# A change to a kernel

A Trainium2 kernel in Tile for eight cores. Each change is traced through the code before it is run; then its result is given, and at the end why.

## The reference

~~~python
import numpy as np
import jax
import jax.numpy as jnp
def _softmax(x, axis=-1):
    return jax.nn.softmax(x, axis=axis)
def _gelu(x):
    return jax.nn.gelu(x, approximate=True)
def _silu(x):
    return jax.nn.silu(x)
def _sigmoid(x):
    return jax.nn.sigmoid(x)
def _layernorm(x, axis=-1, eps=1e-05):
    m = jnp.mean(x, axis=axis, keepdims=True)
    v = jnp.var(x, axis=axis, keepdims=True)
    return (x - m) / jnp.sqrt(v + eps)
def _scatter_add(tgt, idx, src, axis=0):
    return tgt.at[idx].add(src)
def _segment_sum(src, seg, n):
    return jax.ops.segment_sum(src, seg, n)
kernel_name = 'mk_seq_preln_d1_jaxref_r8_99ad74'
def setup_float32(seed: int=0):
    np.random.seed(seed)
    _w = jnp.asarray
    def _L0_attn_setup():
        import jax, jax.numpy as jnp
        import numpy as np
        import math
        HIDDEN = 512
        NUM_HEADS = 32
        HEAD_DIM = HIDDEN // NUM_HEADS
        SCALE = 1.0 / HEAD_DIM
        def _alibi_slopes(n_heads: int) -> np.ndarray:
            cp2 = 2 ** math.floor(math.log2(n_heads))
            base = 2 ** (-2 ** (-(math.log2(cp2) - 3)))
            slopes = base ** np.arange(1, cp2 + 1, dtype=np.float32)
            if cp2 != n_heads:
                extra_base = 2 ** (-2 ** (-(math.log2(2 * cp2) - 3)))
                n_rem = min(cp2, n_heads - cp2)
                extra = extra_base ** np.arange(1, 1 + 2 * n_rem, 2, dtype=np.float32)
                slopes = np.concatenate([slopes, extra])
            return slopes.astype(np.float32)
        key = jax.random.key(0)
        k1, k2, k3, k4, k5 = jax.random.split(key, 5)
        B, S = (2, 256)
        return {'hidden_states': jax.random.normal(k1, (B, S, HIDDEN), dtype=jnp.float32), 'w_attn': jax.random.normal(k2, (HIDDEN, 3 * HIDDEN), dtype=jnp.float32) * 0.02, 'b_attn': jnp.zeros((3 * HIDDEN,), dtype=jnp.float32), 'w_proj': jax.random.normal(k3, (HIDDEN, HIDDEN), dtype=jnp.float32) * 0.02, 'b_proj': jnp.zeros((HIDDEN,), dtype=jnp.float32)}
    _L0_attn_in = _L0_attn_setup()
    def _L0_ffn_setup():
        import jax, jax.numpy as jnp
        import numpy as np
        HIDDEN = 512
        INTER = 1376
        key = jax.random.key(0)
        k0, k1, k2, k3 = jax.random.split(key, 4)
        scale_h = 1.0 / np.sqrt(HIDDEN)
        scale_i = 1.0 / np.sqrt(INTER)
        return {'x': jax.random.normal(k0, (4, 32, HIDDEN), dtype=jnp.float32), 'w_gate': jax.random.normal(k1, (INTER, HIDDEN), dtype=jnp.float32) * scale_h, 'w_up': jax.random.normal(k2, (INTER, HIDDEN), dtype=jnp.float32) * scale_h, 'w_down': jax.random.normal(k3, (HIDDEN, INTER), dtype=jnp.float32) * scale_i}
    _L0_ffn_in = _L0_ffn_setup()
    _d = {'L0_attn_hidden_states': _L0_attn_in['hidden_states'], 'L0_attn_w_attn': _L0_attn_in['w_attn'], 'L0_attn_b_attn': _L0_attn_in['b_attn'], 'L0_attn_w_proj': _L0_attn_in['w_proj'], 'L0_attn_b_proj': _L0_attn_in['b_proj'], 'L0_ffn_w_gate': _L0_ffn_in['w_gate'], 'L0_ffn_w_up': _L0_ffn_in['w_up'], 'L0_ffn_w_down': _L0_ffn_in['w_down']}
    _x0 = _d['L0_attn_hidden_states']
    _d['L0_attn_hidden_states'] = jax.random.normal(jax.random.fold_in(jax.random.key(0), 1), (4, 512, 512), dtype=_x0.dtype)
    del _x0
    return _d
def reference_float32(L0_attn_hidden_states, L0_attn_w_attn, L0_attn_b_attn, L0_attn_w_proj, L0_attn_b_proj, L0_ffn_w_gate, L0_ffn_w_up, L0_ffn_w_down):
    def _L0_attn_ref(hidden_states, w_attn, b_attn, w_proj, b_proj):
        import jax, jax.numpy as jnp
        import numpy as np
        import math
        HIDDEN = 512
        NUM_HEADS = 32
        HEAD_DIM = HIDDEN // NUM_HEADS
        SCALE = 1.0 / HEAD_DIM
        def _alibi_slopes(n_heads: int) -> np.ndarray:
            cp2 = 2 ** math.floor(math.log2(n_heads))
            base = 2 ** (-2 ** (-(math.log2(cp2) - 3)))
            slopes = base ** np.arange(1, cp2 + 1, dtype=np.float32)
            if cp2 != n_heads:
                extra_base = 2 ** (-2 ** (-(math.log2(2 * cp2) - 3)))
                n_rem = min(cp2, n_heads - cp2)
                extra = extra_base ** np.arange(1, 1 + 2 * n_rem, 2, dtype=np.float32)
                slopes = np.concatenate([slopes, extra])
            return slopes.astype(np.float32)
        B, S, _ = hidden_states.shape
        H, D = (NUM_HEADS, HEAD_DIM)
        qkv = hidden_states @ w_attn + b_attn
        q, k, v = jnp.split(qkv, 3, axis=-1)
        q = q.reshape(B, S, H, D)
        k = k.reshape(B, S, H, D)
        v = v.reshape(B, S, H, D)
        scores = jnp.einsum('bqhd,bkhd->bhqk', q, k) * SCALE
        slopes = jnp.asarray(_alibi_slopes(H))
        pos = jnp.arange(S)
        rel = pos[None, :] - pos[:, None]
        bias = slopes[:, None, None] * rel[None, :, :]
        causal = rel <= 0
        scores = jnp.where(causal[None, None], scores + bias[None], -jnp.inf)
        attn = jax.nn.softmax(scores, axis=-1)
        out = jnp.einsum('bhqk,bkhd->bqhd', attn, v).reshape(B, S, HIDDEN)
        return out @ w_proj + b_proj
    def _L0_ffn_ref(x, w_gate, w_up, w_down):
        import jax, jax.numpy as jnp
        import numpy as np
        HIDDEN = 512
        INTER = 1376
        gate = jax.nn.silu(jnp.einsum('bsh,ih->bsi', x, w_gate))
        up = jnp.einsum('bsh,ih->bsi', x, w_up)
        return jnp.einsum('bsi,hi->bsh', gate * up, w_down)
    x = L0_attn_hidden_states
    x = x + _L0_attn_ref(_layernorm(x, axis=-1), L0_attn_w_attn, L0_attn_b_attn, L0_attn_w_proj, L0_attn_b_proj)
    x = x + _L0_ffn_ref(_layernorm(x, axis=-1), L0_ffn_w_gate, L0_ffn_w_up, L0_ffn_w_down)
    return x
_drawn_inputs = setup_float32
def setup_float32(seed=0):
    import zlib
    import numpy as np
    out = dict(_drawn_inputs(seed))
    spreads = {'L0_attn_b_attn': (0.0, 0.1), 'L0_attn_b_proj': (0.0, 0.1)}
    factors = {}
    for name, (base, spread) in spreads.items():
        noise = np.random.default_rng([zlib.crc32(name.encode()), seed]).standard_normal(out[name].shape)
        drawn = base * np.exp(spread * noise) if base else spread * noise
        out[name] = jnp.asarray(drawn.astype(out[name].dtype))
    for name, factor in factors.items():
        out[name] = (out[name] * factor).astype(out[name].dtype)
    return out
def setup_inputs():
    return {k: jnp.asarray(v).astype(jnp.bfloat16) for k, v in setup_float32(0).items()}
def reference(**inputs):
    out = reference_float32(**{k: v.astype(jnp.float32) for k, v in inputs.items()})
    return jax.tree.map(lambda v: v.astype(jnp.bfloat16), out)
~~~

## The kernel

This version passes the check below.

~~~python
import numpy as np
import ml_dtypes
import concourse.bass as bass
import concourse.tile as tile
from concourse import mybir
from concourse.kernels.custom_comms.operand import get_peer_info
from concourse.libnrt import PhysicalAddress, logical_to_physical_core_id
F32 = mybir.dt.float32
BF16 = mybir.dt.bfloat16
ACT = mybir.ActivationFunctionType
ALU = mybir.AluOpType
PSUM = bass.MemoryType.PSUM
ENG = mybir.EngineType
S, H, NH, HD, P = 512, 512, 32, 16, 128
NL = 16
NIT = 11
VC = 17
LIMIT = 15.0
WIDE = (6, 7, 12, 13, 14, 15, 16, 17, 18, 19)
EPS = 1e-5
GROUP = [list(range(8))]
UNITS = (
    (("full", 0, 0), ("last", 0, 1), ("full", 1, 0)),
    (("full", 0, 0), ("full", 0, 1), ("full", 0, 2), ("last", 0, 3), ("full", 1, 2), ("full", 1, 0), ("full", 1, 1)),
)
def input_shard_spec():
    batch = ("core_a", "core_b")
    return {
        "L0_attn_hidden_states": (batch, None, None),
        "L0_ffn_w_gate": (None, batch),
        "L0_ffn_w_up": (None, batch),
        "L0_ffn_w_down": (batch, None),
    }
def _slopes():
    return ((2.0 ** (-0.25)) ** np.arange(1, NH + 1, dtype=np.float64)).reshape(2, 1, NL)
def _decay_table():
    sl = _slopes()
    p = np.arange(P).reshape(1, P, 1)
    lift = np.maximum(0.0, 127.0 * sl - 43.0)
    tab = np.ones((2, P, 6, NL))
    tab[1, :32, 5, :] = 0.0
    tab[:, :, 0, :] = np.exp(sl * (p - 127) + lift)
    for d in range(1, 4):
        tab[:, :, d, :] = np.exp(-128.0 * d * sl)
    tab[:, :, 4, :] = sl
    return tab.astype(np.float32)
def _rel_table():
    q = np.arange(S).reshape(S, 1)
    k = np.arange(S).reshape(1, S)
    rel = np.where(k <= q, (k - q).astype(np.float64), -1e30)
    return rel.reshape(4, P, S).astype(np.float32)
def _code_tables():
    lam = 64.0
    p = np.arange(P)
    bits = np.stack([(p >> b) & 1 for b in range(7)]).astype(np.float64)
    kc = np.zeros((16, P))
    kc[0:7], kc[7:14], kc[14] = bits, 1.0 - bits, 1.0
    qc = lam * kc
    qc[14] = -7.0 * lam
    rows = np.arange(P)
    k_out = np.zeros((P, 2, 4, P))
    q_out = np.zeros((P, 2, 2, 4, P))
    for r in rows:
        k_out[r] = kc[r % 16]
        q_out[r, :, (r // 16) % 2, :, :] = qc[r % 16]
    return k_out.astype(ml_dtypes.bfloat16), q_out.astype(ml_dtypes.bfloat16)
def _head_blocks():
    m = np.zeros((P, 8), dtype=np.float32)
    for p in range(P):
        m[p, p // 16] = 1.0 / 16.0
    return m.astype(ml_dtypes.bfloat16)
def _head_masks():
    m = np.zeros((P, 2), dtype=np.float32)
    for p in range(P):
        m[p, (p // 16) % 2] = 1.0 / 16.0
    return m
def vidx(d, kt):
    return (0, 4, 7, 9)[d] + kt
def peer(arm, rank):
    dst = PhysicalAddress.from_phys(
        logical_to_physical_core_id(arm.logical - arm.logical % 8 + rank, 0), node_id=arm.pa.node_id
    )
    info = get_peer_info(arm.pa, dst)
    return {"pid": info.peer_pid, "routing_id": info.peer_routing_id, "dma_engine_mask": info.peer_dma_mask}
def lanes(arm, rank):
    return bin(peer(arm, rank)["dma_engine_mask"]).count("1")
def kernel(tc, ins, outs):
    nc = tc.nc
    out = outs[0]
    x = ins["L0_attn_hidden_states"]
    w_attn, b_attn = ins["L0_attn_w_attn"], ins["L0_attn_b_attn"]
    w_proj, b_proj = ins["L0_attn_w_proj"], ins["L0_attn_b_proj"]
    w_gate, w_up, w_down = ins["L0_ffn_w_gate"], ins["L0_ffn_w_up"], ins["L0_ffn_w_down"]
    ident_d = nc.inline_tensor(np.eye(P, dtype=np.float32).astype(ml_dtypes.bfloat16), name="identc")
    hm_d = nc.inline_tensor(_head_masks(), name="hmc")
    decay_d = nc.inline_tensor(_decay_table(), name="decayc")
    blk_d = nc.inline_tensor(_head_blocks(), name="blkc")
    rel_d = nc.inline_tensor(_rel_table(), name="relc")
    kcode, qcode = _code_tables()
    kcode_d = nc.inline_tensor(kcode, name="kcodec")
    qcode_d = nc.inline_tensor(qcode, name="qcodec")
    with (
        tc.tile_pool(name="const", bufs=1) as cp,
        tc.tile_pool(name="work", bufs=2) as wp,
        tc.tile_pool(name="prob", bufs=20) as pp,
        tc.tile_pool(name="psc", bufs=2, space=PSUM) as psc,
        tc.tile_pool(name="psa", bufs=2, space=PSUM) as psa,
        tc.tile_pool(name="psv", bufs=2, space=PSUM) as psv,
    ):
        xt = cp.tile([P, 4, H], BF16, name="xt")
        xv = x[0].rearrange("(t p) h -> t p h", p=P)
        for t in range(4):
            (nc.sync if t % 2 == 0 else nc.scalar).dma_start(out=xt[:, t, :], in_=xv[t])
        ident = cp.tile([P, P], BF16, name="ident")
        nc.scalar.dma_start(out=ident[:], in_=ident_d[:])
        mhalf = cp.tile([P, 2], F32, name="mhalf")
        nc.vector.memset(mhalf[:], -0.5)
        scr = cp.tile([P, 2], F32, name="scr")
        nc.scalar.activation(out=scr[:], in_=mhalf[:], func=ACT.Exp)
        par = nc.sync.snap(nc.sync.partition_id() % 2)
        wq = cp.tile([P, 4, 3, 2 * P], BF16, name="wq")
        wq_v = w_attn.rearrange("(k p) (j two c) -> two p k j c", p=P, j=3, two=2)
        wg_n = cp.tile([P, 6, P], BF16, name="wg_n")
        wu_n = cp.tile([P, 6, P], BF16, name="wu_n")
        wd_n = cp.tile([P, 768], BF16, name="wd_n")
        brow = cp.tile([1, 6, P], BF16, name="brow")
        wtab = cp.tile([P, 6, NL], F32, name="wtab")
        nc.sync.dma_start(
            out=brow[0:1, 0:2, :],
            in_=b_attn[0:H].rearrange("(two i c) -> two i c", two=2, i=2)[bass.ds(par, 1)],
        )
        for j in (0, 1):
            nc.sync.dma_start(out=wq[:, :, j, :], in_=wq_v[bass.ds(par, 1), :, :, j, :].squeeze(0))
        nc.scalar.dma_start(
            out=brow[0:1, 2:6, :].rearrange("p (i h) c -> p i h c", i=2),
            in_=b_attn[2 * H : 3 * H].rearrange("(h i c) -> i h c", h=2, i=2).unsqueeze(0),
        )
        hm = cp.tile([P, 2], F32, name="hm")
        nc.scalar.dma_start(out=hm[:], in_=hm_d[:])
        nc.sync.dma_start(out=wtab[:], in_=decay_d[bass.ds(par, 1)].squeeze(0))
        nc.sync.dma_start(out=wg_n[:], in_=w_gate[bass.ds(par * 608, 768), :].rearrange("(m p) h -> p m h", p=P))
        nc.sync.dma_start(out=wu_n[:], in_=w_up[bass.ds(par * 608, 768), :].rearrange("(m p) h -> p m h", p=P))
        nc.sync.dma_start(out=wq[:, :, 2, :], in_=wq_v[bass.ds(par, 1), :, :, 2, :].squeeze(0))
        nc.sync.dma_start(out=wd_n[:], in_=w_down[:, bass.ds(par * 608, 768)])
        xres = cp.tile([P, 2, H], BF16, name="xres")
        nc.sync.dma_start(
            out=xres[:], in_=x[0].rearrange("(c two p) h -> two p c h", two=2, p=P)[bass.ds(par, 1)].squeeze(0)
        )
        wpj = cp.tile([P, 4, H], BF16, name="wpj")
        nc.sync.dma_start(out=wpj[:], in_=w_proj.rearrange("(k p) h -> p k h", p=P))
        bpr = cp.tile([1, H], BF16, name="bpr")
        nc.sync.dma_start(out=bpr[:], in_=b_proj[:].unsqueeze(0))
        km = cp.tile([P, 2, 4, S], BF16, name="km")
        warm = cp.tile([P, 512], BF16, name="warm")
        nc.vector.memset(warm[:], 0.0)
        nc.gpsimd.memset(km[:, 1].bitcast(F32), 0.0)
        one = cp.tile([1, P], BF16, name="one")
        nc.vector.memset(one[:], 1.0)
        nc.vector.memset(km[:, 0].bitcast(F32), 0.0)
        vp = cp.tile([P, 10, NL, VC], BF16, name="vp")
        blk = cp.tile([P, 8], BF16, name="blk")
        nc.sync.dma_start(out=blk[:], in_=blk_d[:])
        wall = [cp.tile([P, 8, 768], BF16, name=f"wall{j}") for j in range(3)]
        xatt = [cp.tile([P, 2, 2, P], BF16, name=f"xatt{c}") for c in range(2)]
        yall = [cp.tile([P, 8, H], BF16, name="yall0")] + [cp.tile([P, 8, H // 2], BF16, name=f"yall1{h}") for h in range(2)]
        att = [cp.tile([P, 2, 2, P], BF16, name=f"att{c}") for c in range(2)]
        for t in yall[1:]:
            nc.gpsimd.memset(t[:].bitcast(F32), 0.0)
        def stoke(n):
            wu = psa.tile([P, 512], F32, name="wu", tag="acc")
            for _ in range(n):
                nc.tensor.matmul(wu[:], lhsT=warm[:, 0:P], rhs=warm[:], start=True, stop=True)
        xnT = cp.tile([P, 4, S], BF16, name="xnT")
        xst = cp.tile([P, 4, 6], F32, name="xst")
        xmv = cp.tile([P, 4, 2], F32, name="xmv")
        xrs = [cp.tile([P, 2], F32, name=f"xrs{u}") for u in range(2)]
        def stats_x(tt):
            nc.vector.bn_stats(out=xst[:, tt, :], in_=xt[:, tt, :])
        def var_x(u):
            for tt in (2 * u, 2 * u + 1):
                nc.vector.bn_aggr(out=xmv[:, tt, :], in_=xst[:, tt, :])
            nc.vector.tensor_scalar_add(out=xrs[u][:], in0=xmv[:, 2 * u : 2 * u + 2, 1], scalar1=EPS)
        def rstd_x(u):
            nc.gpsimd.tensor_tensor(out=xrs[u][:], in0=xrs[u][:], in1=mhalf[:], op=ALU.pow)
        xn_of = {}
        def norm_x(tt):
            u, t = divmod(tt, 2)
            xn = wp.tile([P, H], BF16, name="xn", tag="xn", bufs=4)
            nc.vector.tensor_scalar(
                out=xn[:], in0=xt[:, tt, :], scalar1=xmv[:, tt, 0:1], scalar2=xrs[u][:, t : t + 1], op0=ALU.subtract,
                op1=ALU.mult,
            )
            xn_of[tt] = xn
        def transpose_x(tts, pool, tag):
            pt = pool.tile([P, len(tts), 4, P], BF16, name="pt", tag=tag)
            for n, tt in enumerate(tts):
                for k in range(4):
                    nc.tensor.transpose(pt[:, n, k, :], xn_of[tt][:, k * P : (k + 1) * P], ident[:])
            return pt
        def transpose_copy(tts, pt, put):
            put(
                out=xnT[:, :, tts[0] * P : (tts[-1] + 1) * P].rearrange("p k (t q) -> p t k q", q=P),
                in_=pt[:],
            )
        qm = cp.tile([P, 2, 2, S], BF16, name="qm")
        kT = cp.tile([P, 2, S], BF16, name="kT")
        peak = cp.tile([P, 2, 2, 2], F32, name="peak")
        def spread(i, u, eng):
            toks = slice(256 * u, 256 * u + 256)
            for g in range(4):
                rows = slice(32 * g, 32 * g + 32)
                eng.tensor_copy(out=km[rows, i, g, toks], in_=kT[rows, i, toks])
        bcol = cp.tile([P, 8], F32, name="bcol")
        def bias_columns():
            pb = psa.tile([P, 6], F32, name="pbc", tag="acc")
            for n in range(6):
                nc.tensor.matmul(pb[:, n : n + 1], lhsT=brow[0:1, n, :], rhs=one[:, 0:1], start=True, stop=True)
            nc.scalar.copy(out=bcol[:, 0:6], in_=pb[:])
            nc.scalar.activation(out=bcol[:, 6:8], in_=pb[:, 0:2], func=ACT.Abs)
        acc = {}
        def proj(j, u, i):
            dst = acc[j, u, i] = (psv, psa)[j].tile([P, 256], F32, name="pqk", tag=("pv", "acc")[j])
            toks = slice(256 * u, 256 * u + 256)
            for k in range(4):
                nc.tensor.matmul(
                    dst[:], lhsT=wq[:, k, j, i * P : (i + 1) * P], rhs=xnT[:, k, toks], start=k == 0, stop=k == 3
                )
        def k_store(u, i):
            nc.scalar.copy(out=kT[:, i, 256 * u : 256 * u + 256], in_=acc[1, u, i][:])
        def q_store(u, i):
            pq = acc[0, u, i]
            nc.vector.scalar_tensor_tensor(
                out=qm[:, i, :, 256 * u : 256 * u + 256],
                in0=pq[:].unsqueeze(1).to_broadcast([P, 2, 256]),
                scalar=bcol[:, i : i + 1],
                in1=hm[:].unsqueeze(2).to_broadcast([P, 2, 256]),
                op0=ALU.add,
                op1=ALU.mult,
            )
            nc.vector.tensor_reduce(
                out=peak[:, u, 0, i : i + 1], in_=pq[:], axis=mybir.AxisListType.X, op=ALU.max,
                apply_absolute_value=True,
            )
        def k_peak(u):
            nc.vector.tensor_reduce(
                out=peak[:, u, 1, :], in_=kT[:, :, 256 * u : 256 * u + 256], axis=mybir.AxisListType.X, op=ALU.max,
                apply_absolute_value=True,
            )
        prod = cp.tile([P, 2, 2], BF16, name="prod")
        def bound_products():
            top = cp.tile([P, 2], F32, name="top")
            nc.vector.tensor_tensor(
                out=peak[:, :, 0, :], in0=peak[:, :, 0, :], in1=bcol[:, 6:8].unsqueeze(1).to_broadcast([P, 2, 2]),
                op=ALU.add,
            )
            nc.vector.tensor_tensor(out=top[:], in0=peak[:, 0, 1, :], in1=peak[:, 1, 1, :], op=ALU.max)
            nc.vector.tensor_tensor(
                out=prod[:], in0=peak[:, :, 0, :], in1=top[:].unsqueeze(1).to_broadcast([P, 2, 2]), op=ALU.mult
            )
        def bound_flag():
            okf = cp.tile([1, 33], F32, name="okf")
            oki = cp.tile([1, 1], mybir.dt.int32, name="oki")
            pb = psa.tile([1, 32], F32, name="pb", tag="acc")
            for n in range(4):
                nc.tensor.matmul(
                    pb[:, 8 * n : 8 * n + 8], lhsT=prod[:, n // 2, n % 2 : n % 2 + 1], rhs=blk[:], start=True, stop=True
                )
            nc.vector.tensor_scalar(
                out=okf[:, 0:32], in0=pb[:], scalar1=LIMIT, scalar2=1.0, op0=ALU.is_le, op1=ALU.min, accum_out=okf[:, 32:33]
            )
            nc.vector.tensor_copy(out=oki[:], in_=okf[:, 32:33])
            return oki
        def v_proj(kt, pool, tag):
            pv = pool.tile([P, 2 * P], F32, name="pvp", tag=tag)
            for k in range(4):
                nc.tensor.matmul(
                    pv[:], lhsT=xnT[:, k, kt * P : (kt + 1) * P], rhs=wq[:, k, 2, :], start=k == 0, stop=k == 3
                )
            return pv
        def v_store(kt, pv):
            nc.vector.tensor_tensor(
                out=vp[:, vidx(0, kt), :, 0:16],
                in0=pv[:].rearrange("p (h d) -> p h d", h=NL),
                in1=wtab[:, 0, :].unsqueeze(2).to_broadcast([P, NL, 16]),
                op=ALU.mult,
            )
        def v_scale(d, kt):
            nc.gpsimd.tensor_tensor(
                out=vp[:, vidx(d, kt), :, :],
                in0=vp[:, vidx(0, kt), :, :],
                in1=wtab[:, d, :].unsqueeze(2).to_broadcast([P, NL, VC]),
                op=ALU.mult,
            )
        mine = [cp.tile([P, 768], BF16, name=f"mine{j}") for j in range(3)]
        def weight_prep(j, pool, tag):
            src = (wg_n, wu_n, wd_n)[j]
            pt = pool.tile([P, 6, P], BF16, name="wt", tag=tag)
            for m in range(6):
                blk = src[:, m, :] if j < 2 else src[:, m * P : (m + 1) * P]
                nc.tensor.transpose(pt[:, m, :], blk, ident[:])
            return pt
        def weight_copy(j, pt):
            lo = 0
            if j == 2:
                lo = 1
                nc.vector.tensor_scalar(
                    out=mine[2][:, 0:P], in0=pt[:, 0, :], scalar1=wtab[:, 5, 0:1], scalar2=None, op0=ALU.mult
                )
            nc.vector.tensor_copy(out=mine[j][:, lo * P :], in_=pt[:, lo:, :].rearrange("p m q -> p (m q)"))
        def weight_send(cc, j):
            dst, sem = wall[j], cc.sems[(0, 1, 15)[j]]
            inc = cc.remote_dma_broadcast_einops(
                dst[:], mine[j][:], remote_sem=sem, repeat="R p f -> S p R f", local_sem=cc.sems[(8, 9, 16)[j]]
            )
            cc.wait_inc(sem, inc, acquire=[dst[:]])
        def scores(c, kind, i, kt, gp, wide):
            sc = psc.tile([P, 2, 512], F32, name="sc", tag="sc")
            parts = [(i, 2 * c, 2, 0)] if kind == "full" else [(0, kt, 1, 0), (1, kt, 1, 256)]
            for ii, t, n, o in parts:
                for g in range(2):
                    rg = 2 * gp + g
                    cols = slice(kt * P, (kt + 1) * P)
                    rows = slice(0, P) if wide else slice(32 * rg, 32 * rg + 32)
                    nc.tensor.matmul(
                        sc[:, g, o : o + 256 * n],
                        lhsT=km[:, ii, rg, cols] if wide else kT[rows, ii, cols],
                        rhs=qm[rows, ii, :, t * P : (t + n) * P],
                        start=True,
                        stop=True,
                    )
            return sc
        def prob(c, kind, i, kt, gp, sc):
            pt = pp.tile([P, 2, 2, 2, P], BF16, name="pt", tag="pt")
            nc.scalar.activation(out=pt[:].rearrange("p g t h q -> p (g t h q)"), in_=sc[:].rearrange("p g f -> p (g f)"), func=ACT.Exp)
            if kt >= 2 * c:
                dg = pt[:].rearrange("p g h t q -> p (g h) t q")[:, :, 0, :] if kind == "full" else pt[:].rearrange("p g i h q -> p (g i h) q")
                nc.gpsimd.affine_select(
                    out=dg, in_=dg, pattern=[[0, dg.shape[1]], [1, P]], compare_op=ALU.is_ge, fill=0.0, base=0,
                    channel_multiplier=-1,
                )
            return pt
        pvt = {}
        seen = {}
        def attend(c, kind, i, kt, gp, pt):
            total = (2 * c + 1) * 16 + 8
            parts = [(i, 2 * c, 0), (i, 2 * c + 1, 1)] if kind == "full" else [(0, kt, 0), (1, kt, 1)]
            for ii, t, s in parts:
                if (c, ii) not in pvt:
                    pvt[c, ii] = psv.tile([P, 2, 8, VC], F32, name="pv", tag="pv")
                    seen[c, ii] = 0
                for g in range(2):
                    for hh in range(2):
                        h = 2 * (2 * gp + g) + hh
                        n = seen[c, ii] = seen[c, ii] + 1
                        nc.tensor.matmul(
                            pvt[c, ii][:, t - 2 * c, h, :],
                            lhsT=pt[:, g, hh, s, :] if kind == "full" else pt[:, g, s, hh, :],
                            rhs=vp[:, vidx(t - kt, kt), 8 * ii + h, :],
                            start=n == 1,
                            stop=n == total,
                        )
                if seen[c, ii] == total:
                    normalize(c, ii, pvt[c, ii])
        def normalize(c, i, pv):
            rd = wp.tile([P, 2, 8], F32, name="rd", tag="rd")
            nc.vector.reciprocal(out=rd[:], in_=pv[:, :, :, 16])
            nc.vector.tensor_tensor(
                out=att[c][:, :, i, :].rearrange("p t (h d) -> p t h d", d=HD),
                in0=pv[:, :, :, 0:HD],
                in1=rd[:].unsqueeze(3).to_broadcast([P, 2, 8, HD]),
                op=ALU.mult,
            )
        def exchange(cc, c, parts, sem, local):
            n = 0
            for arm in tc.SwitchCoreId([ENG.Pool], n=128):
                r = arm.logical % 8
                pr = r % 2
                to = peer(arm, r ^ 1)
                n = 0
                for i in parts:
                    cc.remote_dma(xatt[c][:, pr, i, :], att[c][:, 1 - pr, i, :], remote_sem=sem, local_sem=local, **to)
                    n += lanes(arm, r ^ 1)
                for i in parts:
                    nc.gpsimd.tensor_copy(out=xatt[c][:, pr, i, :], in_=att[c][:, pr, i, :])
                cc.wait_inc(
                    local, n, acquire_for_writing=[att[c][:, 1 - pr, i, :] for i in parts], block_collective=True
                )
            cc.wait_inc(sem, n, acquire=[xatt[c][:, h, i, :] for h in range(2) for i in parts])
        sent = {}
        def send_out(cc, piece, y, sem, rows, cols, queues):
            sent[piece] = y
            dst = yall[piece]
            src_v = dst[:].rearrange("p (b two) h -> two p b h", two=2)
            dst_v = out[:, rows, cols].rearrange("b (two p) h -> two p b h", two=2)
            def store():
                for two in range(2):
                    queues[two].dma_start(out=dst_v[two], in_=src_v[two])
            for arm in tc.SwitchCoreId([ENG.Pool] + ([ENG.SP] if piece == 0 else []), n=128):
                r = arm.logical % 8
                if piece == 0:
                    cc.remote_dma(dst[:, r, :], y[:], remote_sem=sem, **peer(arm, 0))
                else:
                    cc.remote_dma(dst[:, r, :], y[:], remote_sem=sem, local_sem=cc.sems[12 + piece], **peer(arm, 0))
                if r == 0:
                    tot = 0
                    for s in range(8):
                        pa = PhysicalAddress.from_phys(
                            logical_to_physical_core_id(arm.logical + s, 0), node_id=arm.pa.node_id
                        )
                        tot += bin(get_peer_info(pa, arm.pa).peer_dma_mask).count("1")
                    cc.wait_inc(sem, tot, acquire=[dst[:]])
                    if piece == 0:
                        store()
                if piece == 2:
                    for p in (1, 2):
                        cc.wait_inc(
                            cc.sems[12 + p], lanes(arm, 0), acquire_for_writing=[sent[p][:]], block_collective=True
                        )
            if piece > 0:
                store()
        late, hold = [], []
        def flush(n=100):
            while late and n:
                late.pop(0)()
                n -= 1
        def post(cc, c, pp_):
            pool, tag = pp_
            po = pool.tile([P, 512], F32, name="po", tag=tag)
            nc.tensor.matmul(po[:], lhsT=ident[:], rhs=xres[:, c, :], start=True, stop=False)
            nc.tensor.matmul(po[:], lhsT=one[:], rhs=bpr[:], start=False, stop=False)
            yield
            attnT = wp.tile([P, 4, P], BF16, name="attnT", tag="attnT")
            for part in ((0, 1),) if c == 0 else ((0,), (1,)):
                n0, nn = 2 * part[0], 2 * len(part)
                pt = pool.tile([P, 4, P], BF16, name="ptp", tag=tag)
                for i in part:
                    for h in range(2):
                        nc.tensor.transpose(pt[:, 2 * i + h, :], xatt[c][:, h, i, :], ident[:])
                if c == 0:
                    nc.vector.tensor_tensor(
                        out=attnT[:], in0=pt[:], in1=bcol[:, 2:6].unsqueeze(2).to_broadcast([P, 4, P]), op=ALU.add
                    )
                else:
                    for n in range(n0, n0 + nn):
                        nc.scalar.activation(
                            out=attnT[:, n, :], in_=pt[:, n, :], func=ACT.Identity, bias=bcol[:, 2 + n : 3 + n]
                        )
                yield
                for n in range(n0, n0 + nn):
                    i, h = divmod(n, 2)
                    nc.tensor.matmul(po[:], lhsT=attnT[:, n, :], rhs=wpj[:, 2 * h + i, :], start=False, stop=n == 3)
                if part == (0,):
                    yield
            st = wp.tile([P, 6], F32, name="st", tag="stb")
            mv = wp.tile([P, 2], F32, name="mv", tag="mvb")
            rs = wp.tile([P, 1], F32, name="rs", tag="rsb")
            xn = wp.tile([P, H], BF16, name="xn2", tag="xn2")
            x1 = wp.tile([P, H], F32, name="x1", tag="x1")
            nc.vector.bn_stats(out=st[:], in_=po[:])
            nc.vector.bn_aggr(out=mv[:], in_=st[:])
            nc.vector.tensor_scalar_add(out=rs[:], in0=mv[:, 1:2], scalar1=EPS)
            nc.gpsimd.tensor_tensor(out=rs[:], in0=rs[:], in1=mhalf[:, 0:1], op=ALU.pow)
            if c == 1:
                nc.scalar.copy(out=x1[:], in_=po[:])
            else:
                nc.vector.tensor_copy(out=x1[:], in_=po[:])
            yield
            pt = pool.tile([P, 4, P], BF16, name="pt2", tag=tag)
            x2T = wp.tile([P, 4, P], BF16, name="x2T", tag="x2T")
            for hf in range(2):
                cols = slice(256 * hf, 256 * hf + 256)
                nc.vector.tensor_scalar(
                    out=xn[:, cols], in0=x1[:, cols], scalar1=mv[:, 0:1], scalar2=rs[:, 0:1],
                    op0=ALU.subtract, op1=ALU.mult,
                )
                for k in (2 * hf, 2 * hf + 1):
                    nc.tensor.transpose(pt[:, k, :], xn[:, k * P : (k + 1) * P], ident[:])
            if c == 0:
                nc.vector.tensor_copy(out=x2T[:], in_=pt[:])
            else:
                nc.vector.tensor_copy(out=x2T[:, 0:2, :], in_=pt[:, 0:2, :])
                nc.scalar.copy(out=x2T[:, 2:4, :], in_=pt[:, 2:4, :])
            yield
            hT = wp.tile([P, NIT, P], BF16, name="hT", tag="hT")
            b0 = 0
            for nb in (2, 2, 4, 2, 1) if c == 0 else (4, 4, 2, 1):
                if c == 1 and nb <= 2:
                    pg = psv.tile([P, 2, 2, P], F32, name="pgs", tag="pv")
                elif nb > 2:
                    pg = psc.tile([P, 2, 4, P], F32, name="pg", tag="sc")
                else:
                    pg = psa.tile([P, 2, 2, P], F32, name="pg", tag="acc")
                th = wp.tile([P, 4, P], F32, name="th", tag="th")
                def gate_part(pg=pg, th=th, b0=b0, nb=nb):
                    nc.vector.scalar_tensor_tensor(
                        out=th[:, 0:nb, :], in0=th[:, 0:nb, :], scalar=1.0, in1=pg[:, 0, 0:nb, :], op0=ALU.add, op1=ALU.mult
                    )
                def up_part(pg=pg, th=th, b0=b0, nb=nb):
                    nc.vector.tensor_tensor(
                        out=hT[:, b0 : b0 + nb, :], in0=th[:, 0:nb, :], in1=pg[:, 1, 0:nb, :], op=ALU.mult
                    )
                for j in range(2):
                    for b in range(nb):
                        it = b0 + b
                        half, m = (0, it) if it < 5 else (1, it - 5)
                        for k in range(4):
                            o = m * P
                            nc.tensor.matmul(
                                pg[:, j, b, :],
                                lhsT=wall[j][:, 2 * k + half, o : o + P],
                                rhs=x2T[:, k, :],
                                start=k == 0,
                                stop=k == 3,
                            )
                        if b == nb - 1 and j == 1:
                            nc.scalar.activation(out=th[:, 0:nb, :], in_=pg[:, 0, 0:nb, :], func=ACT.Tanh, scale=0.5)
                            late.extend([gate_part, up_part])
                            if c == 1 or not hold:
                                flush()
                        yield
                b0 += nb
            ncol = 1 if c == 0 else 2
            w = H // ncol
            for hcol in range(ncol):
                js = 4 // ncol
                pd = psa.tile([P, js, P], F32, name="pd", tag="acc")
                for it in range(NIT):
                    half, m = (0, it) if it < 5 else (1, it - 5)
                    nc.tensor.matmul(
                        pd[:],
                        lhsT=hT[:, it, :],
                        rhs=wall[2][:].rearrange("p (j two) f -> p j two f", two=2)[
                            :, js * hcol : js * hcol + js, half, m * P : m * P + P
                        ],
                        start=it == 0,
                        stop=it == NIT - 1,
                    )
                    if c == 0:
                        yield
                y = wp.tile([P, w], BF16, name="y", tag=f"y{c}")
                nc.vector.scalar_tensor_tensor(
                    out=y[:], in0=pd[:].rearrange("p j q -> p (j q)"), scalar=0.5, in1=x1[:, hcol * w : hcol * w + w],
                    op0=ALU.mult, op1=ALU.add,
                )
                piece = c + hcol
                send_out(
                    cc, piece, y, cc.sems[5 + piece], slice(2 * c * P, (2 * c + 2) * P),
                    slice(hcol * w, hcol * w + w), [nc.sync, nc.scalar if piece == 2 else nc.sync],
                )
        def pump(gen, n):
            for _ in range(n):
                if next(gen, "end") == "end":
                    return
        todo = [(c, *un, gp) for c in range(2) for un in UNITS[c] for gp in range(2)]
        made, raw = [], []
        done = [0]
        def sc(n=1):
            for _ in range(n):
                raw.append(scores(*todo[len(raw)], len(raw) in WIDE))
        def ex(n=1):
            for _ in range(n):
                made.append(prob(*todo[len(made)], raw[len(made)]))
        def at(n=1):
            for _ in range(n):
                attend(*todo[done[0]], made[done[0]])
                done[0] += 1
        def exact():
            vraw = cp.tile([P, 4, NL, HD], BF16, name="vraw")
            slow = cp.tile([P, 4, NL, VC], BF16, name="slow")
            rw = cp.tile([P, NL], F32, name="rw")
            rel = cp.tile([P, S], F32, name="rel")
            sb = cp.tile([P, S], F32, name="sb")
            pr = cp.tile([P, S], BF16, name="pr")
            prT = cp.tile([P, 4, P], BF16, name="prT")
            qs = cp.tile([P, P], BF16, name="qs")
            ks = cp.tile([P, S], BF16, name="ks")
            vs = cp.tile([P, 4, HD], BF16, name="vs")
            tiny = cp.tile([P, 4], F32, name="tiny")
            nc.vector.memset(slow[:], 1.0)
            for kt in (2, 3):
                pv = psc.tile([P, 2 * P], F32, name="xv", tag="sc")
                for k in range(4):
                    nc.tensor.matmul(
                        pv[:], lhsT=xnT[:, k, kt * P : (kt + 1) * P], rhs=wq[:, k, 2, :], start=k == 0, stop=k == 3
                    )
                nc.vector.tensor_copy(out=vraw[:, kt], in_=pv[:].rearrange("p (h d) -> p h d", d=HD))
            for kt in range(2):
                nc.vector.reciprocal(out=rw[:], in_=vp[:, vidx(0, kt), :, 16])
                nc.vector.tensor_tensor(
                    out=vraw[:, kt], in0=vp[:, vidx(0, kt), :, 0:HD], in1=rw[:].unsqueeze(2).to_broadcast([P, NL, HD]),
                    op=ALU.mult,
                )
            for i in range(2):
                for u in range(2):
                    spread(i, u, nc.vector)
            with tc.For_i(0, 4) as t:
                nc.sync.dma_start(out=rel[:], in_=rel_d[bass.ds(t, 1)].squeeze(0))
                with tc.For_i(0, 2) as i, tc.For_i(0, 4) as g, tc.For_i(0, 2) as hh:
                    one = [bass.ds(i, 1), bass.ds(g, 1), bass.ds(hh, 1)]
                    nc.vector.tensor_copy(
                        out=qs[:],
                        in_=qm[:].rearrange("p i h (t q) -> p i h t q", q=P)[:, one[0], one[2], bass.ds(t, 1), :]
                        .squeeze(3).squeeze(2).squeeze(1),
                    )
                    nc.vector.tensor_copy(out=ks[:], in_=km[:, one[0], one[1], :].squeeze(2).squeeze(1))
                    nc.vector.tensor_copy(
                        out=vs[:],
                        in_=vraw[:].rearrange("p k (i g h) d -> p i g h k d", i=2, h=2)[:, one[0], one[1], one[2]]
                        .squeeze(3).squeeze(2).squeeze(1),
                    )
                    nc.vector.tensor_copy(
                        out=tiny[:, 3:4],
                        in_=wtab[:, 4, :].rearrange("p (i g h) -> p i g h", i=2, h=2)[:, one[0], one[1], one[2]]
                        .squeeze(3).squeeze(2),
                    )
                    ps = psc.tile([P, S], F32, name="xs", tag="sc")
                    nc.tensor.matmul(ps[:], lhsT=qs[:], rhs=ks[:], start=True, stop=True)
                    nc.vector.scalar_tensor_tensor(
                        out=sb[:], in0=rel[:], scalar=tiny[:, 3:4], in1=ps[:], op0=ALU.mult, op1=ALU.add
                    )
                    nc.vector.tensor_reduce(
                        out=tiny[:, 0:1], in_=sb[:], axis=mybir.AxisListType.X, op=ALU.max, negate=True
                    )
                    nc.scalar.activation(
                        out=pr[:], in_=sb[:], func=ACT.Exp, bias=tiny[:, 0:1], accum_out=tiny[:, 1:2]
                    )
                    px = psc.tile([P, 4, P], BF16, name="px", tag="sc")
                    for kt in range(4):
                        nc.tensor.transpose(px[:, kt, :], pr[:, kt * P : (kt + 1) * P], ident[:])
                    nc.vector.tensor_copy(out=prT[:], in_=px[:])
                    po = psc.tile([P, HD], F32, name="xo", tag="sc")
                    for kt in range(4):
                        nc.tensor.matmul(
                            po[:], lhsT=prT[:, kt, :], rhs=vs[:, kt, :], start=kt == 0, stop=kt == 3
                        )
                    nc.vector.reciprocal(out=tiny[:, 2:3], in_=tiny[:, 1:2])
                    nc.vector.tensor_scalar(
                        out=slow[:].rearrange("p t (i g h) d -> p t i g h d", i=2, h=2)[
                            :, bass.ds(t, 1), one[0], one[1], one[2], 0:HD
                        ].squeeze(4).squeeze(3).squeeze(2).squeeze(1),
                        in0=po[:], scalar1=tiny[:, 2:3], scalar2=None, op0=ALU.mult,
                    )
            nc.sync.dma_start(out=kT[:].rearrange("p i (t k) -> p i t k", t=4), in_=kcode_d[:])
            nc.sync.dma_start(out=qm[:].rearrange("p i h (t q) -> p i h t q", q=P), in_=qcode_d[:])
            for u in range(2):
                spread(0, u, nc.vector)
            nc.vector.memset(vp[:, 4:10], 0.0)
            nc.vector.memset(wtab[:, 1:4, :], 0.0)
            nc.vector.memset(wtab[:, 0, :], 1.0)
            nc.vector.memset(xnT[:, :, 256:512], 0.0)
            for kt in (2, 3):
                nc.vector.tensor_copy(out=xnT[:, kt - 2, kt * P : (kt + 1) * P], in_=ident[:])
                nc.vector.tensor_copy(
                    out=wq[:, kt - 2, 2, :].rearrange("p (h d) -> p h d", d=HD), in_=slow[:, kt, :, 0:HD]
                )
            nc.vector.tensor_copy(out=vp[:, 0:4], in_=slow[:])
            for t in range(2):
                for i in range(2):
                    nc.vector.tensor_copy(
                        out=att[0][:, t, i, :].rearrange("p (h d) -> p h d", d=HD), in_=slow[:, t, 8 * i : 8 * i + 8, 0:HD]
                    )
            for (c, kind, i, kt, gp), pt in list(zip(todo, made))[done[0] :]:
                nc.vector.memset(pt[:], 0.0)
                if kt >= 2 * c:
                    for s in range(1 if kind == "full" else 2):
                        for g in range(2):
                            nc.vector.tensor_copy(
                                out=pt[:, g, :, s, :] if kind == "full" else pt[:, g, s], in_=ident[:].unsqueeze(1).to_broadcast([P, 2, P])
                            )
        with tc.collective(
            replica_groups=GROUP,
            shared_outs=[t[:] for t in wall] + [xatt[0][:], xatt[1][:]] + [t[:] for t in yall],
            sems=17,
        ) as cc:
            with tc.manual_schedule(engines={ENG.PE, ENG.Activation, ENG.DVE, ENG.Pool}):
                vcopy, scopy = nc.vector.tensor_copy, nc.scalar.copy
                stats_x(0)
                stats_x(1)
                var_x(0)
                rstd_x(0)
                stats_x(2)
                norm_x(0)
                norm_x(1)
                stoke(11)
                p0 = transpose_x([0], psc, "sc")
                p1 = transpose_x([1], psc, "sc")
                transpose_copy([0], p0, vcopy)
                transpose_copy([1], p1, scopy)
                stats_x(3)
                var_x(1)
                rstd_x(1)
                nc.gpsimd.tensor_copy(
                    out=vp[:, 0:4, :, 16], in_=wtab[:, 0, :].unsqueeze(1).to_broadcast([P, 4, NL])
                )
                bias_columns()
                proj(0, 0, 0)
                proj(1, 0, 0)
                k_store(0, 0)
                spread(0, 0, nc.gpsimd)
                q_store(0, 0)
                proj(1, 0, 1)
                proj(0, 0, 1)
                k_store(0, 1)
                sc(2)
                ex(2)
                q_store(0, 1)
                norm_x(2)
                norm_x(3)
                wt = weight_prep(0, psa, "acc")
                weight_copy(0, wt)
                pv0 = v_proj(0, psa, "acc")
                sc()
                p2 = transpose_x([2, 3], psv, "pv")
                ex()
                v_store(0, pv0)
                transpose_copy([2, 3], p2, vcopy)
                weight_send(cc, 0)
                sc()
                pv1 = v_proj(1, psa, "acc")
                v_store(1, pv1)
                k_peak(0)
                v_scale(1, 0)
                ex()
                sc()
                ex()
                proj(0, 1, 0)
                proj(1, 1, 0)
                k_store(1, 0)
                q_store(1, 0)
                sc()
                ex()
                proj(0, 1, 1)
                proj(1, 1, 1)
                k_store(1, 1)
                q_store(1, 1)
                k_peak(1)
                bound_products()
                for d, kt in ((2, 0), (3, 0)):
                    v_scale(d, kt)
                at(4)
                sc()
                ex()
                oki = bound_flag()
                at(2)
                sc()
                ex()
                wts = [weight_prep(j, psa, "acc") for j in (1, 2)]
                safe = nc.values_load(oki[0:1, 0:1], min_val=0, max_val=1)
                with tc.If(safe == 0):
                    exact()
                exchange(cc, 0, [0, 1], cc.sems[2], cc.sems[10])
                weight_copy(1, wts[0])
                weight_send(cc, 1)
                first = post(cc, 0, (psa, "acc"))
                last = post(cc, 1, (psv, "pv"))
                sc()
                ex()
                pv2 = v_proj(2, psa, "acc")
                weight_copy(2, wts[1])
                v_store(2, pv2)
                sc()
                ex()
                pv3 = v_proj(3, psa, "acc")
                v_store(3, pv3)
                for d, kt in ((1, 1), (2, 1), (1, 2)):
                    v_scale(d, kt)
                weight_send(cc, 2)
                at()
                sc()
                ex()
                spread(0, 1, nc.vector)
                spread(1, 1, nc.vector)
                spread(1, 0, nc.vector)
                pump(first, 1)
                at()
                sc()
                ex()
                pump(first, 1)
                at()
                sc()
                ex()
                pump(first, 1)
                at()
                sc()
                ex()
                at()
                sc()
                ex()
                at()
                pump(first, 1)
                sc()
                ex()
                at()
                pump(first, 1)
                for n in (1, 2, 2, 2):
                    sc()
                    ex()
                    at()
                    pump(first, n)
                    if done[0] == 14:
                        exchange(cc, 1, [0], cc.sems[3], cc.sems[11])
                at()
                pump(first, 1)
                at()
                pump(last, 1)
                at()
                exchange(cc, 1, [1], cc.sems[4], cc.sems[12])
                for j in range(3):
                    cc.wait_inc(
                        cc.sems[(8, 9, 16)[j]], nc.gpsimd.remote_dma_broadcast_local_sem_inc,
                        acquire_for_writing=[mine[j][:]], block_collective=True,
                    )
                pump(first, 2)
                pump(last, 1)
                pump(first, 2)
                pump(last, 1)
                pump(first, 3)
                pump(last, 1)
                pump(first, 1)
                hold.append(1)
                pump(last, 1)
                pump(first, 5)
                pump(last, 1)
                flush()
                hold.clear()
                pump(last, 7)
                pump(first, 1000)
                pump(last, 1000)
~~~

## The check

Each version is built for the chip and then run in the instruction-level simulator with its race detector on. The run must end, and the outputs must be finite and agree with the reference within bounds. A version can fail by a data race, a semaphore race, a deadlock, NaN or inf, wrong values, a read of memory that it has not written, or a refusal by the build. The simulator fills memory that was never written with NaN and refuses most reads of bytes that still belong to an earlier tile. Tile gives a tile its slot at its first write; tiles of one tag take their slots in the order in which the code first writes them, while other ready work may be reordered; a deadlock over slots is found when the kernel is built. The race detector takes semaphore waits and drains, with what follows from them, as order. Queue order serves between TensorE's matmuls and transposes, except in the row-tile case below; on another engine it does not order a compute instruction's write after an earlier compute instruction's read, whatever the distance. It also counts as data races, when nothing orders them, two engines on one PSUM bank and 32-partition quadrant, reads included; two matmuls from different row tiles of one tiling mode into one bank and quadrant; and two Pool instructions in which different Q7 cores both read or both write the same 16 partitions, the cores being counted from each operand's start partition. A wait on an engine's compute instruction covers its earlier compute instructions. Most reads of SBUF or PSUM bytes last written under another tensor's name are refused, padding included.

## Change 1, to the kernel above

~~~diff
--- before.py
+++ after.py
@@ -16,7 +16,7 @@
 NIT = 11
 VC = 17
 LIMIT = 15.0
-WIDE = (6, 7, 12, 13, 14, 15, 16, 17, 18, 19)
+WIDE = (6, 7, 14, 15)
 EPS = 1e-5
 GROUP = [list(range(8))]
 UNITS = (
@@ -449,6 +449,8 @@
                 for n in range(n0, n0 + nn):
                     i, h = divmod(n, 2)
                     nc.tensor.matmul(po[:], lhsT=attnT[:, n, :], rhs=wpj[:, 2 * h + i, :], start=False, stop=n == 3)
+                    if c == 0 and n == 1:
+                        yield
                 if part == (0,):
                     yield
             st = wp.tile([P, 6], F32, name="st", tag="stb")
@@ -483,7 +485,7 @@
             yield
             hT = wp.tile([P, NIT, P], BF16, name="hT", tag="hT")
             b0 = 0
-            for nb in (2, 2, 4, 2, 1) if c == 0 else (4, 4, 2, 1):
+            for nb in (2, 2, 4, 3) if c == 0 else (4, 4, 2, 1):
                 if c == 1 and nb <= 2:
                     pg = psv.tile([P, 2, 2, P], F32, name="pgs", tag="pv")
                 elif nb > 2:
@@ -768,9 +770,15 @@
                 at()
                 sc()
                 ex()
-                spread(0, 1, nc.vector)
+                pump(first, 1)
+                at()
+                sc()
+                ex()
+                pump(first, 1)
                 spread(1, 1, nc.vector)
-                spread(1, 0, nc.vector)
+                at()
+                sc()
+                ex()
                 pump(first, 1)
                 at()
                 sc()
@@ -779,30 +787,26 @@
                 at()
                 sc()
                 ex()
+                at()
+                sc()
+                ex()
+                at()
                 pump(first, 1)
-                at()
-                sc()
-                ex()
-                at()
-                sc()
-                ex()
-                at()
-                pump(first, 1)
-                sc()
-                ex()
-                at()
-                pump(first, 1)
-                for n in (1, 2, 2, 2):
+                sc()
+                ex()
+                at()
+                assert done[0] == 14
+                exchange(cc, 1, [0], cc.sems[3], cc.sems[11])
+                for n in (2, 2, 2):
                     sc()
                     ex()
+                    pump(first, n)
                     at()
-                    pump(first, n)
-                    if done[0] == 14:
-                        exchange(cc, 1, [0], cc.sems[3], cc.sems[11])
+                pump(first, 2)
+                at()
+                pump(last, 1)
                 at()
                 pump(first, 1)
-                at()
-                pump(last, 1)
                 at()
                 exchange(cc, 1, [1], cc.sems[4], cc.sems[12])
                 for j in range(3):
@@ -810,19 +814,21 @@
                         cc.sems[(8, 9, 16)[j]], nc.gpsimd.remote_dma_broadcast_local_sem_inc,
                         acquire_for_writing=[mine[j][:]], block_collective=True,
                     )
+                pump(first, 1)
+                pump(last, 1)
+                pump(first, 2)
+                pump(last, 1)
+                pump(first, 6)
+                hold.append(1)
+                pump(last, 1)
                 pump(first, 2)
                 pump(last, 1)
                 pump(first, 2)
-                pump(last, 1)
-                pump(first, 3)
-                pump(last, 1)
-                pump(first, 1)
-                hold.append(1)
-                pump(last, 1)
-                pump(first, 5)
+                flush(1)
+                pump(first, 8)
                 pump(last, 1)
                 flush()
                 hold.clear()
-                pump(last, 7)
+                pump(last, 8)
                 pump(first, 1000)
                 pump(last, 1000)
~~~

### Trace

1. Hunks, in order.
 - `WIDE = (6, 7, 14, 15)`: items 12, 13 and 16 to 19 read `kT` in 32-row tiles instead of `km`.
 - `post`: for `c == 0`, a new `yield` after n=1, inside `po`'s accumulation group (tag "acc").
 - Gate groups for `c == 0`: (2, 2, 4, 3) replaces (2, 2, 4, 2, 1). The 3-block takes a `psc` tile, tag "sc".
 - `spread(0, 1)` and `spread(1, 0)` go; `spread(1, 1)` stays, later; pumps and `at`/`sc`/`ex` are regrouped.
 - The loop is shortened, an assert added, and `exchange(cc, 1, [0])` moved.
 - Tail: new pump counts, `flush(1)`, `pump(last, 8)`.

2. Item numbering. `todo` gives c=0 items 0–5. For c=1: 6,7 = full i0 kt0; 8,9 = i0 kt1; 10,11 = i0 kt2; 12,13 = last kt3; 14,15 = full i1 kt2; 16,17 = i1 kt0; 18,19 = i1 kt1. Before `exact`, `sc` runs 2+1+1+1+1+1+1 = 8 times and `at` 6 times. Two more `sc`/`ex` pairs (8, 9) precede `weight_send(cc, 2)`.

3. New sequence by hand, including the unchanged `ex()` and `pump(first, 1)` between hunks.
 - at→7, sc 10, f1.
 - at→8, sc 11, f2, `spread(1, 1)`.
 - at→9, sc 12, f3.
 - at→10, sc 13, f4.
 - at→11, sc 14.
 - at→12, sc 15, at→13, f5.
 - sc 16, at→14.

 The assert holds. The loop makes items 17, 18, 19, pumps f6–f11 and attends to 17. Then f12–13, at→18, l1, at→19, f14, at→20. All 20 items are scored and attended, and each `at` follows its `ex`.

4. Does any wide item read `km` bytes no longer spread? Items 6,7 read `km[:, 0, rg, 0:128]`, which `spread(0, 0, nc.gpsimd)` fills. Items 14,15 read `km[:, 1, rg, 256:384]`, filled by `spread(1, 1, nc.vector)` six `sc` calls ahead of nothing else that reads it (correction: three calls ahead of item 14). The off-block rows are zero from the two memsets. Nothing on the main path reads the dropped ranges. Closed.

5. Are the newly narrow items right? They use `kT[rows, ii, cols]` and `qm[rows, ii, ...]`, with `rows` covering one 32-row group of two heads. `qm` was masked by `hm`, so each half of the output keeps one head. The wide form only adds zero rows, so the results agree. For 12,13 ("last", kt=3), each output is 256 columns at offset 0 or 256. `k_store(1, 0)` and `k_store(1, 1)` wrote tokens 256–511 and the u=0 stores the rest. Equal values.

6. Could two row tiles meet in one bank? `sc` is [P, 2, 512] F32, so g=0 and g=1 have separate 2 KiB banks. Row tile `rg = 2*gp + g` is fixed for each g, even in the two parts of a "last" item. The next tile in the same slot waits for the Exp that reads the old one, and that Exp waits for its matmuls. The Trainium skill puts the PSUM collision at one bank and quadrant between row tiles; that combination never arises unsynchronised here.

7. The fallback branch. `exact()` puts code tables in `kT` and `qm`, and itself spreads i=0. Items 8–13 and 16–19 read `kT` directly. Items 14,15 read `km` after the outer `spread(1, 1)`, which copies the codes. `qcode` is zero in the other head of each 32-row group, so narrow contraction is also right there. The stale `km[:, 1, :, 0:256]` has no reader.

8. The extra yield leaves `po` open between n=1 and n=2. at(10) and item 13's scores run there, in `psv` and `psc` banks. The Trainium skill says `first_mm` clears the written bits only in its own bank and quadrants, so `po`'s partial sum survives. "acc" has two slots: `po` and `ptp`. Nothing else asks for that tag while they are held, since `pv3` and the weight transposes were read earlier. Closed.

9. Yields of `first`: f1 po, f2 attnT, f3 new, f4 statistics, f5 x2T, f6–9 and f10–13 the two 2-blocks, f14–21 the 4-block, f22–27 the 3-block, f28–38 the down matmuls.

 The 3-block has b0 = 8 and writes `hT[:, 8:11, :]`; m = 3..5 ends at column 768. `pg[:, j, 0:3, :]` is 384 F32 in each bank, and `th` has room for 4. The total is 2+2+4+3 = 11 = NIT.

10. Can `psc` slots deadlock? f14 is the first `pg` in "sc", after all 20 score tiles were written and passed to `ex`. It is released by the flush at f21. f22 takes the other slot. `last`'s first gate block begins at l7.

 Tail counts: f15, l2, f16–17, l3, f18–23, hold, l4, f24–25, l5, f26–27, `flush(1)`, f28–35, l6, `flush()`, l7–14. f21 is before `hold.append(1)`, so it flushes at once. Only f27 is held, and both of its readers are emitted before l7. No PE request precedes the release it needs.

11. Does a down matmul read `hT` before `up_part` is emitted? `flush(1)` emits only `gate_part`. f28 is it=0 and f35 is it=7, so blocks 0–7 are read, all written by the flushes at f9, f13 and f21. The full `flush()` then emits `up_part` for 8–10, and `pump(first, 1000)` resumes at it=8. The margin is exactly zero, yet correct. l7–l14 is `last`'s whole first 4-block, flushed at l14 with `late` otherwise empty.

12. `psv` slots: `pvt[1, 0]` completes at 6×8 + 2×4 = 56 on item 13, that is at done = 14, so normalisation precedes `exchange(cc, 1, [0])`. l1 then has that slot while `pvt[1, 1]` holds the other. l2 asks for another only after item 19 closes `pvt[1, 1]`. Closed.

13. Could the moved exchange block Pool in a cycle? `first`'s pow is at f4, and the affine_selects of items 14,15 come before it; items 16–19 have kt 0 or 1 and need none. PE, DVE and ACT reach the second normalisation without a later Pool instruction. Semaphores 3, 11, 4, 12 keep separate uses, and partner cores run the same order. l2 reads `xatt[1][:, h, 0, :]` after its acquire; l4's i=1 reads follow the second exchange.

14. Forecast. The riskiest access is the `hT` read in f28–f35 with `up_part` held; `pump(first, 8)` stops it at block 7. The second risk, wide item 14, is closed by `spread(1, 1, nc.vector)`. No tracked place yields a fault, so the version should pass.

Verdict before the run: it passes the check (chance of passing: 90 in 100).

### Result

The version passed the check.

## Why change 1 passed

A near version produced NaN or inf:

~~~text
concourse.bass_interp.WorkerFailure: Worker process crashed during simulation: 1 (exit code 1), 2 (exit code 1), 3 (exit code 1), 4 (exit code 1), 5 (exit code 1), 6 (exit code 1), 7 (exit code 1), 8 (exit code 1)
Worker 1 raised bass_rust.NonfiniteError: ptp_1960 has 16384 nan elements, 100%
(The other workers' errors are in this exception's `raised`, and on stderr.)
~~~

From that version to this one:

~~~diff
--- before.py
+++ after.py
@@ -796,4 +796,6 @@
                 ex()
                 at()
+                assert done[0] == 14
+                exchange(cc, 1, [0], cc.sems[3], cc.sems[11])
                 for n in (2, 2, 2):
                     sc()
@@ -801,6 +803,4 @@
                     pump(first, n)
                     at()
-                    if done[0] == 14:
-                        exchange(cc, 1, [0], cc.sems[3], cc.sems[11])
                 pump(first, 2)
                 at()
~~~

The easiest place to break is the first half of core-pair exchange 1. `attend` counts 6 before `weight_send(cc, 2)` and reaches 14 just ahead of `for n in (2, 2, 2)`. There `pvt[1, 0]` gets its 56th contribution (48 from items 6–11, 8 from items 12–13), so `normalize` has filled `att[1][:, :, 0, :]`. The lines `assert done[0] == 14` and `exchange(cc, 1, [0], cc.sems[3], cc.sems[11])` send it at that point.

The near version kept the test `if done[0] == 14` inside the loop, after `at()`. Its three trips see 15, 16 and 17, so the exchange is never traced. In the original kernel the loop began at 13 and its first trip reached 14, which protected the same test there.

Without the call, nothing writes `xatt[1][:, :, 0, :]` and no `wait_inc` names it. The second `exchange` covers only part 1. `last` then transposes that memory into `ptp`. The message reports 16384 NaN elements, which is 128 × 128, one transpose: likely the first, h = 0, of part 0. The deciding rule comes from the check's statement: never-written memory holds NaN.

On a chip. No chip run of this version is shown, and a pass in the simulator leaves that open.

The trace in hindsight. Step 3 decided it: its hand count reaches at→14 before the loop, and step 12's 56 confirms that the half is complete there. Step 13 supplies the acquire before l2 reads `xatt[1][:, h, 0, :]`. Step 14 ranks the held `up_part` and item 14 as the risks and leaves out the exchange's position, though the earlier steps close it. The one false count is step 4's "six `sc` calls ahead"; `spread(1, 1, nc.vector)` stands three calls ahead of item 14, as that step itself corrects. If "it" in step 13 means the pow at f4, the order given there is also wrong: by step 3, f4 comes before the `ex()` calls of items 14 and 15, which emit their affine_selects. The pow and both selects still precede the moved exchange, so that step's conclusion stands. The pass agrees with the `hT` margin in step 11, the slot counts in steps 10 and 12, and the yield numbering in step 9. The fallback branch of step 7 is argued from code; no printed result shows that it was taken.

To carry over. When a loop's trips are dropped or moved while an equality test on a running counter stays inside, recount the counter at each test. If it skips the value, list every buffer that the untaken call would have written.
